# Activation transposes in all phases moved from TensorE plus a VectorE copy to DMA transposes on the sync queue

A Trainium2 kernel in raw Bass for eight cores, reviewed for correctness before it was run.

## The reference

~~~python
import numpy as np
import jax
import jax.numpy as jnp
def _softmax(x, axis=-1):
    return jax.nn.softmax(x, axis=axis)
def _gelu(x):
    return jax.nn.gelu(x, approximate=True)
def _silu(x):
    return jax.nn.silu(x)
def _sigmoid(x):
    return jax.nn.sigmoid(x)
def _layernorm(x, axis=-1, eps=1e-5):
    m = jnp.mean(x, axis=axis, keepdims=True)
    v = jnp.var(x, axis=axis, keepdims=True)
    return (x - m) / jnp.sqrt(v + eps)
def _scatter_add(tgt, idx, src, axis=0):
    return tgt.at[idx].add(src)
def _segment_sum(src, seg, n):
    return jax.ops.segment_sum(src, seg, n)
kernel_name = 'mk_sandwich_d2_jaxref_1024_d2db8f'
def setup_inputs(seed: int = 0):
    np.random.seed(seed)
    _w = jnp.asarray
    def _L0_attn_setup():
        import jax, jax.numpy as jnp
        import numpy as np
        B, S, D_IN, D_OUT = (4, 2048, 1024, 1024)
        key = jax.random.key(seed)
        ks = jax.random.split(key, 7)
        return {'X': jax.random.normal(ks[0], (B, S, D_IN), dtype=jnp.float32), 'Wq': jax.random.normal(ks[1], (D_IN, D_OUT), dtype=jnp.float32) * (1.0 / np.sqrt(D_IN)), 'bq': jax.random.normal(ks[2], (D_OUT,), dtype=jnp.float32) * 0.02, 'Wk': jax.random.normal(ks[3], (D_IN, D_OUT), dtype=jnp.float32) * (1.0 / np.sqrt(D_IN)), 'bk': jax.random.normal(ks[4], (D_OUT,), dtype=jnp.float32) * 0.02, 'Wv': jax.random.normal(ks[5], (D_IN, D_OUT), dtype=jnp.float32) * (1.0 / np.sqrt(D_IN)), 'bv': jax.random.normal(ks[6], (D_OUT,), dtype=jnp.float32) * 0.02}
    _L0_attn_in = _L0_attn_setup()
    def _L0_ffn_setup():
        import jax, jax.numpy as jnp
        import numpy as np
        DIM = 1024
        def _reference_tuple_inner(x, W_r, W_k, W_v, mu_r, mu_k):
            B, T, C = x.shape
            x_prev = jnp.concatenate([jnp.zeros((B, 1, C), x.dtype), x[:, :-1, :]], axis=1)
            xr = mu_r * x + (1.0 - mu_r) * x_prev
            xk = mu_k * x + (1.0 - mu_k) * x_prev
            r = jax.nn.sigmoid(jnp.einsum('btc,dc->btd', xr, W_r))
            k = jnp.einsum('btc,dc->btd', xk, W_k)
            k_act = jnp.square(jax.nn.relu(k))
            out = r * jnp.einsum('btc,dc->btd', k_act, W_v)
            new_state = x[:, -1, :]
            return (out, new_state)
        key = jax.random.key(seed)
        ks = jax.random.split(key, 6)
        B, T, C = (8, 2048, DIM)
        x = jax.random.normal(ks[0], (B, T, C), dtype=jnp.float32)
        s = 1.0 / np.sqrt(C)
        W_r = jax.random.uniform(ks[1], (C, C), jnp.float32, -s, s)
        W_k = jax.random.uniform(ks[2], (C, C), jnp.float32, -s, s)
        W_v = jax.random.uniform(ks[3], (C, C), jnp.float32, -s, s)
        mu_r = jax.random.uniform(ks[4], (C,), jnp.float32)
        mu_k = jax.random.uniform(ks[5], (C,), jnp.float32)
        return {'x': x, 'W_r': W_r, 'W_k': W_k, 'W_v': W_v, 'mu_r': mu_r, 'mu_k': mu_k}
    _L0_ffn_in = _L0_ffn_setup()
    def _L1_attn_setup():
        import jax, jax.numpy as jnp
        import numpy as np
        import math
        INPUT_WIDTH = 1024
        KEY_WIDTH = 64
        VALUE_WIDTH = 64
        NUM_HEADS = 16
        key = jax.random.key(seed)
        k_x, k_q, k_k, k_v, k_p = jax.random.split(key, 5)
        n, s = (2, 2048)
        scale = 1.0 / math.sqrt(INPUT_WIDTH)
        X = jax.random.normal(k_x, (n, s, INPUT_WIDTH), dtype=jnp.float32)
        Wq = jax.random.uniform(k_q, (INPUT_WIDTH, NUM_HEADS * KEY_WIDTH), jnp.float32, -scale, scale)
        Wk = jax.random.uniform(k_k, (INPUT_WIDTH, NUM_HEADS * KEY_WIDTH), jnp.float32, -scale, scale)
        Wv = jax.random.uniform(k_v, (INPUT_WIDTH, NUM_HEADS * VALUE_WIDTH), jnp.float32, -scale, scale)
        p_scale = 1.0 / math.sqrt(NUM_HEADS * VALUE_WIDTH)
        Wpost = jax.random.uniform(k_p, (NUM_HEADS * VALUE_WIDTH, INPUT_WIDTH), jnp.float32, -p_scale, p_scale)
        return {'X': X, 'Wq': Wq, 'Wk': Wk, 'Wv': Wv, 'Wpost': Wpost}
    _L1_attn_in = _L1_attn_setup()
    def _L1_ffn_setup():
        import jax, jax.numpy as jnp
        import numpy as np
        DIM = 1024
        HIDDEN = 3072
        SCALE = 1.0 / 127.0
        def _dequant(w_int, dtype):
            return w_int.astype(dtype) * jnp.asarray(SCALE, dtype)
        key = jax.random.key(seed)
        k_x, k_g, k_u, k_d = jax.random.split(key, 4)
        x = jax.random.normal(k_x, (4, 2048, DIM), dtype=jnp.float32)
        w_gate = jax.random.randint(k_g, (HIDDEN, DIM), -127, 128, dtype=jnp.int32)
        w_up = jax.random.randint(k_u, (HIDDEN, DIM), -127, 128, dtype=jnp.int32)
        w_down = jax.random.randint(k_d, (DIM, HIDDEN), -127, 128, dtype=jnp.int32)
        return {'x': x, 'w_gate': w_gate, 'w_up': w_up, 'w_down': w_down}
    _L1_ffn_in = _L1_ffn_setup()
    _d = {
        "L0_attn_X": _L0_attn_in["X"],
        "L0_attn_Wq": _L0_attn_in["Wq"],
        "L0_attn_bq": _L0_attn_in["bq"],
        "L0_attn_Wk": _L0_attn_in["Wk"],
        "L0_attn_bk": _L0_attn_in["bk"],
        "L0_attn_Wv": _L0_attn_in["Wv"],
        "L0_attn_bv": _L0_attn_in["bv"],
        "L0_ffn_W_r": _L0_ffn_in["W_r"],
        "L0_ffn_W_k": _L0_ffn_in["W_k"],
        "L0_ffn_W_v": _L0_ffn_in["W_v"],
        "L0_ffn_mu_r": _L0_ffn_in["mu_r"],
        "L0_ffn_mu_k": _L0_ffn_in["mu_k"],
        "L1_attn_Wq": _L1_attn_in["Wq"],
        "L1_attn_Wk": _L1_attn_in["Wk"],
        "L1_attn_Wv": _L1_attn_in["Wv"],
        "L1_attn_Wpost": _L1_attn_in["Wpost"],
        "L1_ffn_w_gate": _L1_ffn_in["w_gate"],
        "L1_ffn_w_up": _L1_ffn_in["w_up"],
        "L1_ffn_w_down": _L1_ffn_in["w_down"],
    }
    _x0 = _d["L0_attn_X"]
    _d["L0_attn_X"] = jax.random.normal(jax.random.fold_in(jax.random.key(seed), 1), (16, 2048, 1024), dtype=_x0.dtype)
    del _x0
    return _d
def reference(L0_attn_X, L0_attn_Wq, L0_attn_bq, L0_attn_Wk, L0_attn_bk, L0_attn_Wv, L0_attn_bv, L0_ffn_W_r, L0_ffn_W_k, L0_ffn_W_v, L0_ffn_mu_r, L0_ffn_mu_k, L1_attn_Wq, L1_attn_Wk, L1_attn_Wv, L1_attn_Wpost, L1_ffn_w_gate, L1_ffn_w_up, L1_ffn_w_down):
    def _L0_attn_ref(X, Wq, bq, Wk, bk, Wv, bv):
        import jax, jax.numpy as jnp
        import numpy as np
        B, S, D_IN, D_OUT = (4, 2048, 1024, 1024)
        Q = X @ Wq + bq
        K = X @ Wk + bk
        V = X @ Wv + bv
        dk = jnp.sqrt(jnp.asarray(D_OUT, dtype=X.dtype))
        S_ = jnp.einsum('bqd,bkd->bqk', Q, K)
        S_ = jnp.tril(S_) / dk
        A = jax.nn.softmax(S_, axis=2)
        out = jnp.einsum('bqk,bql->bql', A, V)
        return out
    def _L0_ffn_ref(x, W_r, W_k, W_v, mu_r, mu_k):
        import jax, jax.numpy as jnp
        import numpy as np
        DIM = 1024
        def _reference_tuple_inner(x, W_r, W_k, W_v, mu_r, mu_k):
            B, T, C = x.shape
            x_prev = jnp.concatenate([jnp.zeros((B, 1, C), x.dtype), x[:, :-1, :]], axis=1)
            xr = mu_r * x + (1.0 - mu_r) * x_prev
            xk = mu_k * x + (1.0 - mu_k) * x_prev
            r = jax.nn.sigmoid(jnp.einsum('btc,dc->btd', xr, W_r))
            k = jnp.einsum('btc,dc->btd', xk, W_k)
            k_act = jnp.square(jax.nn.relu(k))
            out = r * jnp.einsum('btc,dc->btd', k_act, W_v)
            new_state = x[:, -1, :]
            return (out, new_state)
        return _reference_tuple_inner(x, W_r, W_k, W_v, mu_r, mu_k)[0]
    def _L1_attn_ref(X, Wq, Wk, Wv, Wpost):
        import jax, jax.numpy as jnp
        import numpy as np
        import math
        INPUT_WIDTH = 1024
        KEY_WIDTH = 64
        VALUE_WIDTH = 64
        NUM_HEADS = 16
        n, s, _ = X.shape
        Q = (X @ Wq).reshape(n, s, NUM_HEADS, KEY_WIDTH)
        K = (X @ Wk).reshape(n, s, NUM_HEADS, KEY_WIDTH)
        V = (X @ Wv).reshape(n, s, NUM_HEADS, VALUE_WIDTH)
        inv_sqrt_d = 1.0 / math.sqrt(KEY_WIDTH)
        raw_attn = jnp.einsum('bshe,bthe->bsth', Q, K * inv_sqrt_d)
        attn = jax.nn.softmax(raw_attn, axis=2)
        A = jnp.einsum('bsth,bthe->bshe', attn, V).reshape(n, s, NUM_HEADS * VALUE_WIDTH)
        A = jax.nn.gelu(A, approximate=False)
        P = A @ Wpost
        return X + P
    def _L1_ffn_ref(x, w_gate, w_up, w_down):
        import jax, jax.numpy as jnp
        import numpy as np
        DIM = 1024
        HIDDEN = 3072
        SCALE = 1.0 / 127.0
        def _dequant(w_int, dtype):
            return w_int.astype(dtype) * jnp.asarray(SCALE, dtype)
        wg = _dequant(w_gate, x.dtype)
        wu = _dequant(w_up, x.dtype)
        wd = _dequant(w_down, x.dtype)
        gate = jnp.einsum('bsd,hd->bsh', x, wg)
        up = jnp.einsum('bsd,hd->bsh', x, wu)
        h = jax.nn.silu(gate) * up
        return jnp.einsum('bsh,dh->bsd', h, wd)
    x = L0_attn_X
    x = x + _layernorm(_L0_attn_ref(_layernorm(x, axis=-1), L0_attn_Wq, L0_attn_bq, L0_attn_Wk, L0_attn_bk, L0_attn_Wv, L0_attn_bv), axis=-1)
    x = x + _layernorm(_L0_ffn_ref(_layernorm(x, axis=-1), L0_ffn_W_r, L0_ffn_W_k, L0_ffn_W_v, L0_ffn_mu_r, L0_ffn_mu_k), axis=-1)
    x = x + _layernorm(_L1_attn_ref(_layernorm(x, axis=-1), L1_attn_Wq, L1_attn_Wk, L1_attn_Wv, L1_attn_Wpost), axis=-1)
    x = x + _layernorm(_L1_ffn_ref(_layernorm(x, axis=-1), L1_ffn_w_gate, L1_ffn_w_up, L1_ffn_w_down), axis=-1)
    return x
~~~

## The kernel before

This version passed the check below.

Parts that the change does not touch are left out, as marked.

~~~python
import numpy as np
import concourse.bass as bass
import concourse.mybir as mybir
from concourse.bass_utils import run_bass_kernel_spmd
F32 = mybir.dt.float32
BF16 = mybir.dt.bfloat16
I32 = mybir.dt.int32
AF = mybir.ActivationFunctionType
ALU = mybir.AluOpType
AX = mybir.AxisListType
NSEQ = 2
S = 2048
D = 1024
DC = 8
NT = 16
NG = 4
TG = 512
HC = 24
EPS = 1e-5
SILU_EPS = EPS * (2.0 * 127.0 ** 3) ** 2
KB = 1024
U = 0.22
class Line:
    def __init__(self, nc, name, eng=None):
        self.name = name
        self.sem = nc.alloc_semaphore(name)
# ... lines 27 to 37 left out
    def inc(self, ins):
        ins.then_inc(self.sem, 1)
        self.n += 1
        return (self, self.n)
    def dma(self, ins):
        ins.then_inc(self.sem, 16)
        self.n += 16
# ... lines 45 to 47 left out
class Build:
# ... lines 49 to 61 left out
    def sb(self, name, cols, dt):
# ... lines 63 to 66 left out
        return t
    def slot(self, name):
        if name not in self.slots:
            self.slots[name] = Line(self.nc, name)
# ... lines 71 to 79 left out
    def tick(self, us):
# ... lines 81 to 86 left out
        self.inside = False
    def until(self, table, key):
        while key not in table:
            self.queue.pop(0)[2]()
# ... lines 91 to 94 left out
class Norm:
    RING = 8
# ... lines 97 to 101 left out
    def stats(self, src, ready):
        B = self.B
# ... lines 104 to 113 left out
    def root(self, c, var, t, by=None):
        B = self.B
# ... lines 116 to 132 left out
def consts(B):
# ... lines 134 to 145 left out
    P = B.POOL
# ... lines 147 to 161 left out
    B.t_const = P.inc(g.iota(B.cnt16[:], [[-128, NT]], base=2047, channel_multiplier=-1,
                             allow_small_or_imprecise_dtypes=True))
def transpose_tile(B, src, bank, dst, ready, bank_free, dst_free):
    nc = B.nc
    B.PE.wait(*ready)
    B.PE.wait(bank_free, B.t_const)
    for c in range(DC):
        ins = nc.tensor.transpose(bank[:, c * 128:(c + 1) * 128], src[:, c * 128:(c + 1) * 128], B.ident[:])
    t_pe = B.PE.inc(ins)
    B.DVE.wait(t_pe)
    B.DVE.wait(*dst_free)
    t = B.DVE.inc(nc.vector.tensor_copy(dst, bank.rearrange("p (c d) -> p c d", d=128)))
    B.tick(1.1)
    return t_pe, t
class Rings:
    def __init__(self, B):
# ... lines 178 to 184 left out
        self.xa_tok, self.xt_tok = {}, {}
        self.xa_done, self.xt_done, self.o_done, self.h_done = {}, {}, {}, {}
        self.o_n = self.h_n = 0
        self.pt_free = None
    def load_xa(self, n):
        if n >= len(self.xa_list) or n in self.xa_tok:
            return
        B = self.B
        src, need = self.xa_list[n]
        if n >= 3:
            B.SP.wait(B.until(self.xa_done, n - 3))
        if need is not None:
            B.SP.wait(B.until(*need))
        self.xa_tok[n] = B.slot(f"dXa{n % 3}").dma(B.nc.sync.dma_start(out=self.xa[n % 3][:], in_=src))
    def load_xt(self, n):
        if n >= len(self.xt_list) or n in self.xt_tok:
            return
        B = self.B
        src, need = self.xt_list[n]
        if n >= 4:
            B.SP.wait(B.until(self.xt_done, n - 4))
        if need is not None:
            B.SP.wait(B.until(*need))
        self.xt_tok[n] = B.slot(f"dXt{n % 4}").dma(B.nc.sync.dma_start(out=self.xt[n % 4][:], in_=src))
    def take_o(self):
        n = self.o_n
        self.o_n += 1
        return n, self.o[n % 3], (self.B.until(self.o_done, n - 3) if n >= 3 else None)
    def turn(self, norm, src, ready, dst, dst_free, lag, then, used):
        B = self.B
        j, sc, bi, t = norm.run(src, ready)
        def apply():
            n = self.h_n
            self.h_n += 1
            h = self.h[n % 2]
            B.ACT.wait(t, B.until(self.h_done, n - 2) if n >= 2 else None)
            B.ACT.wait(*ready)
            ta = norm.done[j] = B.act(h[:], src[:], AF.Identity, scale=sc, bias=bi)
            used(ta, sc, bi, j, t)
            def flip():
                self.h_done[n], td = transpose_tile(B, h, B.p_t[:], dst, [ta], self.pt_free, dst_free())
                self.pt_free = td
                then(td)
            B.after(2.2, flip)
        B.after(lag, apply)
def phase_a1(B, W, SCR, R, A2):
    nc = B.nc
    PE, ACT, DVE, POOL, SP = B.PE, B.ACT, B.DVE, B.POOL, B.SP
    v, g, y = nc.vector, nc.gpsimd, nc.sync
    B.off = B.w0
    wv = B.sb("a_wv", DC * D, BF16)
    mm = B.sb("a_m", DC * D, BF16)
    o1 = B.off
    wqT = B.sb("a_wqT", DC * D, BF16)
    wkT = B.sb("a_wkT", DC * D, BF16)
    B.off = o1
    h0b = B.sb("a_h0b", DC * S, BF16)
    h0a = B.sb("a_h0a", DC * S, BF16)
    h0 = [h0a, h0b]
    B.off = B.e1
    gs = [B.sb(f"a_g{i}", DC * TG, BF16) for i in range(2)]
    es = [B.sb(f"a_e{i}", S, BF16) for i in range(2)]
    bvb = B.sb("a_bv", D, F32)
    bqk = B.sb("a_bqk", 16, F32)
    bqkb = B.sb("a_bqkb", 16, BF16)
    bpr = B.sb("a_bpr", 8, F32)
    bbs = B.sb("a_bbs", 2, F32)
    uw = B.sb("a_u", 8, F32)
    wb = B.sb("a_w", 8, BF16)
    cq = B.sb("a_cq", 16, F32)
    sm = B.sb("a_sm", 8 * 4, F32)
    pre = Norm(B, "a_pre", EPS)
    post = Norm(B, "a_post", EPS)
    assert B.off <= B.e2
    p_s = B.ps[:, 0:2048]
    p_v = B.ps[:, 2048:3072]
    p_g = B.p_n[:]
    tile = lambda T: W["x"][T // NT, (T % NT) * 128:(T % NT + 1) * 128, :]
    st_tok = B.x1_tok
    R.xa_list += [(tile(T), None) for T in range(32)] + A2.lists
    R.xt_list += [(tile(T), None) for T in range(32)] + A2.lists
    for T in range(3):
        R.load_xa(T)
    ls = B.slot("dBias")
    ls.dma(y.dma_start(out=bqk[:], in_=W["l0_bqk"]))
    t_b = ls.dma(y.dma_start(out=bvb[:], in_=W["l0_bvb"]))
    w_tok = {}
    for nm, dst in (("l0_wqT", wqT), ("l0_wkT", wkT), ("l0_wv", wv)):
        w_tok[nm] = B.slot("d" + nm).dma(g.dma_start(
            out=dst[:].rearrange("p (c d) -> p c d", d=D),
            in_=W[nm].rearrange("(c p) d -> p c d", p=128)))
    h_done = {}
    t_wfree = {}
    t_sc = {}
    g_ev = {}
    def prep(T):
        s, i = divmod(T, NT)
        R.load_xa(T)
        dst = h0[s][:].rearrange("p (c s) -> p c s", s=S)[:, :, i * 128:(i + 1) * 128]
        def used(ta, sc, bi, j, t):
            R.xa_done[T] = ta
            R.load_xa(T + 3)
        R.turn(pre, R.xa[T % 3], [R.xa_tok[T]], dst, lambda: [t_wfree[0]] if s else [], 3.6,
               lambda t: h_done.__setitem__(T, t), used)
    for T in range(8):
        prep(T)
# ... lines 291 to 296 left out
    t_bb = DVE.inc(v.tensor_reduce(bbs[:, 1:2], bpr[:], axis=AX.X, op=ALU.add))
    ev = [None, None, None, None]
    PE.wait(w_tok["l0_wqT"], w_tok["l0_wkT"])
    n = 0
    for dc in range(DC):
        for half in range(2):
# ... lines 303 to 310 left out
            t = PE.inc(ins)
            dst = mm[:, dc * D + half * 512: dc * D + (half + 1) * 512]
            src = p_s[:, b * 512:(b + 1) * 512]
            if n % 2:
                ACT.wait(t)
                ev[b] = B.act(dst, src, AF.Identity)
            else:
                DVE.wait(t)
                ev[b] = DVE.inc(v.tensor_copy(dst, src))
            n += 1
    t_m = list(ev)
# ... lines 322 to 342 left out
    def g_chunk(G, oc):
# ... lines 344 to 347 left out
        PE.wait(gb_free[b], *t_m)
        PE.wait(B.until(h_done, 4 * G + 3))
        for dc in range(DC):
            ins = nc.tensor.matmul(
# ... lines 352 to 361 left out
    def w_col(G):
# ... lines 363 to 371 left out
        if G >= 2:
            DVE.wait(B.until(ov_tok, 4 * (G - 2) + 3))
        for k, sign in ((0, -1.0), (8, 1.0)):
            gb_free[0] = cq_tok[G] = DVE.inc(v.tensor_scalar(
# ... lines 376 to 386 left out
    def tile_step(T):
# ... lines 388 to 413 left out
        if T >= 4:
            DVE.wait(B.until(ov_tok, T - 4))
        t = DVE.inc(v.tensor_tensor(p_s[:, ncols - 128: ncols], p_s[:, ncols - 128: ncols], B.cmask[:], op=ALU.add))
        DVE.wait(t)
# ... lines 418 to 435 left out
        if G < 7:
            g_chunk(G + 1, 2 * ti)
        else:
            A2.k_half(0, 2 * ti)
        PE.wait(w_tok["l0_wv"], *v_free)
# ... lines 441 to 454 left out
        def root():
            B.until(res, "r")
            POOL.wait(res["r"], t_st)
            t = POOL.inc(g.tensor_tensor(cc(10), c(5), c(7), op=ALU.mult))
# ... lines 459 to 462 left out
            def apply():
                ACT.wait(t, t_st)
                ta = post.done[j] = B.act(o[:], o[:], AF.Identity, scale=sc, bias=bi)
                def add():
                    x = R.xt[T % 4]
                    POOL.wait(ta, R.xt_tok[T])
                    tp = R.o_done[ko] = POOL.inc(g.tensor_tensor(x[:], x[:], o[:], op=ALU.add))
                    SP.wait(tp)
                    R.xt_done[T] = st_tok[T] = B.slot(f"dX1s{T % 4}").dma(
                        y.dma_start(out=SCR["x1"][s, i * 128:(i + 1) * 128, :], in_=x[:]))
                B.after(1.5, add)
            B.after(2.6, apply)
        B.after(2.4, root)
        if G < 7:
            g_chunk(G + 1, 2 * ti + 1)
            if ti == 3:
                w_col(G + 1)
        else:
            A2.k_half(0, 2 * ti + 1)
    for T in range(32):
        tile_step(T)
        if T == 15:
            A2.load("f0_wkT", [t_sc[15]])
            A2.load("f0_wvT", [t_sc[15]])
        if 2 <= T < 2 + HC:
            B.weight_casts(T - 2)
        if T == 27:
            A2.load("f0_wrT", [B.g_done])
            A2.mix(0, "k", 0.0)
        if T == 28:
            A2.xr_free = t_sc[27]
            A2.mix(0, "r", 0.0)
    A2.load("l1_wv", [B.v_done])
    A2.load("l1_wq", [t_sc[31], B.v_done])
    A2.load("l1_wk", [t_sc[31], B.v_done])
    return dict(s=s_free, v=v_free, g=gb_free[0], sc=t_sc[31])
class PhaseA2:
    def __init__(self, B, W, SCR, R):
        self.B, self.W, self.SCR, self.R = B, W, SCR, R
        B.off = B.w0
        self.wv = B.sb("b_wv", DC * D, BF16)
        self.fr = B.sb("b_fr", DC * D, BF16)
        self.wq = B.sb("b_wq", DC * D, BF16)
        self.wk = B.sb("b_wk", DC * D, BF16)
        self.fk = B.sb("b_fk", DC * D, BF16)
        self.fv = B.sb("b_fv", DC * D, BF16)
        B.off = B.e1
        self.xr = B.sb("b_xr", DC * TG, BF16)
        self.h2 = B.sb("b_h2", DC * TG, BF16)
        self.th = B.sb("b_th", D, F32)
        self.vs = [B.sb(f"b_vs{i}", D, BF16) for i in range(2)]
        self.post = Norm(B, "b_post", 4.0 * EPS)
        self.pre2 = Norm(B, "b_pre2", EPS)
        B.off = B.e2
        self.hx = B.sb("b_hx", DC * 520, BF16)
        self.xk = B.sb("b_xk", DC * TG, BF16)
        self.ka = B.sb("b_ka", DC * TG, BF16)
        self.dd = [B.sb(f"b_d{i}", TG, BF16) for i in range(2)]
        self.t2 = [B.sb(f"b_t{i}", D, BF16) for i in range(4)]
        self.mu = B.sb("b_mu", 16, F32)
        self.nq = B.sb("b_nq", 2 * 16, F32)
        self.nx = B.sb("b_nx", 32, F32)
        self.pre = Norm(B, "b_pre", EPS)
        self.hx3 = self.hx[:].rearrange("p (c s) -> p c s", s=520)
        self.dst = {"f0_wkT": self.fk, "f0_wrT": self.fr, "f0_wvT": self.fv,
                    "l1_wq": self.wq, "l1_wk": self.wk, "l1_wv": self.wv}
        self.w_tok = {}
        self.t2_free = [[] for _ in range(4)]
        self.t2_n = 0
        self.carry = None
        self.tr1 = {}
        self.tr2 = {}
        self.mixk, self.mixr = {}, {}
        self.k_pe, self.r_pe, self.kv_pe, self.v_pe = {}, {}, {}, {}
        self.ka_tok = {}
        self.xr_free = None
        self.pair_free = [[], [], []]
        self.n_pair = 0
        self.pn_free = None
        self.th_free = None
        self.vs_free = [None, None]
        self.x2_tok = {}
        self.kh_free = None
        self.qk_red = {}
        tile = lambda T: SCR["x1"][T // NT, (T % NT) * 128:(T % NT + 1) * 128, :]
        self.lists = [(tile(T), (B.x1_tok, T)) for T in range(32)]
        self.t_mu = B.slot("dMu").dma(B.nc.sync.dma_start(out=self.mu[:], in_=W["f0_mu"]))
    def load(self, nm, need):
        B = self.B
        B.POOL.wait(*need)
        self.w_tok[nm] = B.slot("d" + nm).dma(B.nc.gpsimd.dma_start(
            out=self.dst[nm][:].rearrange("p (c d) -> p c d", d=D),
            in_=self.W[nm].rearrange("(c p) d -> p c d", p=128)))
    def t2_take(self):
        k = self.t2_n % 4
        self.t2_n += 1
        return k
    def prep1(self, G, ti):
        B, R = self.B, self.R
        v = B.nc.vector
        T = 4 * G + ti
        n = 32 + T
        R.load_xa(n)
        dst = self.hx3[:, :, 8 + ti * 128: 8 + (ti + 1) * 128]
        def carry():
            if ti == 0:
                if G:
                    B.DVE.wait(B.until(self.mixr, G - 1), self.mixk[G - 1])
                if G % 4 == 0:
                    B.DVE.inc(v.memset(self.hx3[:, :, 7:8], 0.0))
                else:
                    B.DVE.inc(v.tensor_copy(self.hx3[:, :, 7:8], self.hx3[:, :, 519:520]))
                self.carry = B.DVE.tok()
            return [self.carry]
        def used(ta, sc, bi, j, t):
            R.xa_done[n] = ta
            R.load_xa(n + 3)
        R.turn(self.pre, R.xa[n % 3], [R.xa_tok[n]], dst, carry, 4.2, lambda t: self.tr1.__setitem__(T, t), used)
    def mix(self, G, which, gap):
        B = self.B
        v = B.nc.vector
        base, dst = (8, self.xk) if which == "k" else (0, self.xr)
        def piece(c):
            B.DVE.wait(self.t_mu, B.until(self.tr1, 4 * G + 3), self.carry)
            if which == "k":
                B.DVE.wait(self.k_pe.get((G - 1, 7)))
            else:
                B.DVE.wait(self.xr_free)
            h1 = self.hx[:, c * 520 + 8: c * 520 + 520]
            hp = self.hx[:, c * 520 + 7: c * 520 + 519]
            d = self.dd[c % 2]
            t = B.DVE.inc(v.tensor_tensor(d[:], h1, hp, op=ALU.subtract))
            B.DVE.wait(t)
            t = B.DVE.inc(v.scalar_tensor_tensor(dst[:, c * TG:(c + 1) * TG], d[:],
                                                 self.mu[:, base + c: base + c + 1], hp, op0=ALU.mult, op1=ALU.add))
            if c == DC - 1:
                (self.mixk if which == "k" else self.mixr)[G] = t
        for c in range(DC):
            if gap:
                B.after(c * gap, lambda c=c: piece(c))
            else:
                piece(c)
    def chunk(self, out, w, oc, act):
        nc = self.B.nc
        for dc in range(DC):
            ins = nc.tensor.matmul(out, w[:, dc * D + oc * 128: dc * D + (oc + 1) * 128],
                                   act[:, dc * TG:(dc + 1) * TG], start=(dc == 0), stop=(dc == DC - 1))
        return self.B.PE.inc(ins)
    def rows(self, out, w, half, act, ti):
        nc = self.B.nc
        for dc in range(DC):
            ins = nc.tensor.matmul(out, act[:, dc * TG + ti * 128: dc * TG + (ti + 1) * 128],
                                   w[:, dc * D + half * 512: dc * D + (half + 1) * 512],
                                   start=(dc == 0), stop=(dc == DC - 1))
        return self.B.PE.inc(ins)
    def k_half(self, G, oc):
        B = self.B
        B.PE.wait(self.kh_free, B.g_free(), B.until(self.mixk, G), self.w_tok["f0_wkT"])
        t = self.k_pe[(G, oc)] = self.chunk(B.p_n[:], self.fk, oc, self.xk)
        k = self.t2_take()
        B.ACT.wait(t, *self.t2_free[k])
        self.kh_free = B.act(self.t2[k][:, 0:TG], B.p_n[:], AF.Relu)
        B.DVE.wait(self.kh_free)
        t = B.DVE.inc(B.nc.vector.tensor_tensor(self.ka[:, oc * TG:(oc + 1) * TG], self.t2[k][:, 0:TG],
                                                self.t2[k][:, 0:TG], op=ALU.mult))
        self.t2_free[k] = [t]
        self.ka_tok[(G, oc)] = t
        B.tick(8 * U)
    def pair(self):
# ... lines 632 to 634 left out
    def two(self, w_name, act, need, feature, idx):
        B = self.B
        i, bank = self.pair()
        B.PE.wait(*self.pair_free[i])
        B.PE.wait(*need)
        B.PE.wait(self.w_tok[w_name])
        w = self.dst[w_name]
        for h in range(2):
            if feature:
                t = self.chunk(bank[:, h * 512:(h + 1) * 512], w, 2 * idx + h, act)
            else:
                t = self.rows(bank[:, h * 512:(h + 1) * 512], w, h, act, idx)
            if h == 0:
                B.tick(8 * U)
        return i, bank, t
    def keys(self, G, p):
        B = self.B
        i, bank, t = self.two("f0_wkT", self.xk, [B.until(self.mixk, G)], True, p)
        self.k_pe[(G, 2 * p + 1)] = t
        k = self.t2_take()
        B.ACT.wait(t, *self.t2_free[k])
        ta = B.act(self.t2[k][:], bank, AF.Relu)
        self.pair_free[i] = [ta]
        def square():
            B.DVE.wait(ta, self.kv_pe[4 * G - 1])
            t = B.DVE.inc(B.nc.vector.tensor_tensor(self.ka[:, 2 * p * TG:(2 * p + 2) * TG], self.t2[k][:],
                                                    self.t2[k][:], op=ALU.mult))
# ... lines 662 to 665 left out
    def f_tile(self, G, ti):
        B, R = self.B, self.R
        nc = B.nc
        T = 4 * G + ti
        n = 32 + T
        s, i_ = divmod(T, NT)
        R.load_xt(n)
        i, bank, t = self.two("f0_wrT", self.xr, [B.until(self.mixr, G)], False, ti)
        self.r_pe[T] = self.xr_free = t
        B.ACT.wait(t, self.th_free)
        t_th = B.act(self.th[:], bank, AF.Tanh, scale=0.5)
        self.pair_free[i] = [t_th]
        B.tick(8 * U)
        i, bank, t = self.two("f0_wvT", self.ka, [B.until(self.ka_tok, (G, oc)) for oc in range(8)], False, ti)
        self.kv_pe[T] = t
        ko, o, t_of = R.take_o()
        B.DVE.wait(t, t_th, t_of)
        t = B.DVE.inc(nc.vector.scalar_tensor_tensor(o[:], self.th[:], 1.0, bank, op0=ALU.add, op1=ALU.mult))
        self.pair_free[i] = [t]
        self.th_free = t
        j, sc, bi, t2 = self.post.run(o, [t])
        x = R.xt[n % 4]
        def apply():
            B.ACT.wait(t2, t)
            ta = self.post.done[j] = B.act(o[:], o[:], AF.Identity, scale=sc, bias=bi)
            def add():
                B.POOL.wait(ta, R.xt_tok[n])
                tp = R.o_done[ko] = B.POOL.inc(nc.gpsimd.tensor_tensor(x[:], x[:], o[:], op=ALU.add))
                B.after(2.6, lambda: self.prep2(T, n, tp))
# ... lines 695 to 697 left out
    def prep2(self, T, n, tp):
        B, R = self.B, self.R
# ... lines 700 to 702 left out
        dst = self.h2[:].rearrange("p (c s) -> p c s", s=TG)[:, :, ti * 128:(ti + 1) * 128]
        def used(ta, sc, bi, j, t):
            B.POOL.wait(t)
            B.POOL.inc(B.nc.gpsimd.tensor_copy(B.ab2[:, T * 2: T * 2 + 1], sc))
            t = B.POOL.inc(B.nc.gpsimd.tensor_copy(B.ab2[:, T * 2 + 1: T * 2 + 2], bi))
            self.pre2.done[j] = t
            B.SP.wait(tp, ta)
            R.xt_done[n] = self.x2_tok[T] = B.slot(f"dX2s{n % 4}").dma(
                B.nc.sync.dma_start(out=self.SCR["x2"][s, i * 128:(i + 1) * 128, :], in_=x[:]))
# ... lines 712 to 714 left out
    def v_tile(self, G, ti):
        B = self.B
        T = 4 * G + ti
# ... lines 718 to 723 left out
        self.pair_free[i] = [ta]
        B.SP.wait(ta)
        self.vs_free[T % 2] = B.kvq_tok[(s, "v", i_)] = B.slot(f"dVs{T % 2}").dma(B.nc.sync.dma_start(
            out=self.SCR["v"][s].rearrange("c p (t e) -> p c t e", e=128)[:, :, i_, :],
            in_=vs[:].rearrange("p (c e) -> p c e", e=128)))
        B.tick(8 * U)
    def qk(self, G, is_q, p):
        B = self.B
# ... lines 732 to 747 left out
        self.pair_free[i] = [te]
        B.SP.wait(te)
        td = B.slot(f"dQs{k1}").dma(nc.sync.dma_start(out=out, in_=q[:].rearrange("p (c t) -> p c t", t=TG)))
        B.kvq_tok[(s, is_q, g, p)] = td
# ... lines 752 to 779 left out
    def bound(self, s):
        B = self.B
        nc = B.nc
        v = nc.vector
        nx = self.nx
        B.DVE.wait(B.until(self.qk_red, (4 * s + 3, False, 3)))
        t = B.DVE.inc(v.tensor_reduce(nx[:, 0:4], self.nq[:, s * 16:(s + 1) * 16].rearrange("p (c g) -> p c g", g=4),
                                      axis=AX.X, op=ALU.max))
# ... lines 788 to 804 left out
    def run(self, left, PB):
        B, R = self.B, self.R
# ... lines 807 to 836 left out
class PhaseB:
    NK = 3
    NW = 3
    def __init__(self, B, W, SCR):
        self.B, self.W, self.SCR = B, W, SCR
        NK, NW = self.NK, self.NW
# ... lines 843 to 876 left out
    def load_job(self, J):
        if J >= 64:
            return
        B, SCR, NK = self.B, self.SCR, self.NK
        y = B.nc.sync
        G, pc = divmod(J, 8)
        s, g = divmod(G, NG)
        B.SP.wait(B.kvq_tok[(s, True, g, pc // 2)], B.kvq_tok[(s, "v", 15)], B.kvq_tok[(s, "v", 14)])
        for g4 in range(4):
            B.SP.wait(B.kvq_tok[(s, False, g4, pc // 2)])
        if J >= NK:
            B.SP.wait(self.job_pe[J - NK])
        sl = B.slot(f"dKVQ{J % NK}")
        sl.dma(y.dma_start(out=self.qb[J % NK][:], in_=SCR["q"][s, g, pc]))
        sl.dma(y.dma_start(out=self.kb[J % NK][:], in_=SCR["k"][s, pc]))
        self.kvq_ld[J] = sl.dma(y.dma_start(out=self.vb[J % NK][:], in_=SCR["v"][s, pc]))
    def prefetch(self, free):
        B = self.B
        self.early = free
        B.SP.wait(*free)
        for J in range(self.NK):
            self.load_job(J)
    def start(self):
        B, W = self.B, self.W
# ... lines 901 to 916 left out
    def att(self):
        B, NK = self.B, self.NK
        nc = B.nc
        v = nc.vector
        PE, ACT, DVE = B.PE, B.ACT, B.DVE
# ... lines 922 to 928 left out
        def scores(J, tc):
# ... lines 930 to 939 left out
            t = PE.inc(nc.tensor.matmul(bank[:, 512:1024], k_[64:128, tc * 128:(tc + 1) * 128], q_[64:128, :],
                                        start=True, stop=True, tile_position=(64, 0)))
            ACT.wait(t, pt_free[n % 4], B.until(B.negm_tok, s))
            te = B.act(self.pt[n % 4][:], bank, AF.Exp, bias=B.negm[:, s * 8 + pc: s * 8 + pc + 1])
            ps_free[b] = [te]
# ... lines 945 to 963 left out
        def finish(J, t_pe):
            G, pc = divmod(J, 8)
            self.job_pe[J] = t_pe
            DVE.wait(t_pe, B.until(self.a_tok, divmod(J - 1, 8)) if J else None)
            t_s = DVE.inc(v.tensor_copy(self.sums[:], p_l))
            t_cp = st["ev"] = DVE.inc(v.tensor_copy(self.pvs[:], p_o))
# ... lines 970 to 982 left out
        for J in range(64):
            for k in range(NT // 2):
# ... lines 985 to 988 left out
                B.tick(1.5)
                yield (J, k)
        for a in prev:
            weigh(*a)
        B.tick(1.0)
        yield (64, 0)
    def gelu(self, G):
        B = self.B
        for c in range(4):
            B.ACT.wait(B.until(self.a_tok, (G, 2 * c)), B.until(self.a_tok, (G, 2 * c + 1)))
            ap = self.aa[G % 2][:, c * 1024:(c + 1) * 1024]
            self.gel_tok[G] = B.act(ap, ap, AF.Gelu)
    def load_x2(self, G, ti):
        B = self.B
        T = 4 * G + ti
        s, i = divmod(T, NT)
        if T >= 3:
            B.SP.wait(B.until(self.xs_done, T - 3))
        self.x_tok[T] = B.slot(f"dX{T % 3}").dma(
            B.nc.sync.dma_start(out=self.xt[T % 3][:], in_=self.SCR["x2"][s, i * 128:(i + 1) * 128, :]))
    def load_w(self, G, hc):
        B, NW = self.B, self.NW
        n = G * HC + hc
        if n >= 8 * HC:
            return
        j = n % NW
        if n >= NW:
            B.SP.wait(self.gu_pe[n - NW])
        sl = B.slot(f"dWgu{j}")
        B.SP.wait(B.cast_tok)
        sl.dma(B.nc.sync.dma_start(out=self.wg[j][:], in_=self.SCR["wg"][hc % HC]))
        self.wgu_ld[n] = sl.dma(B.nc.sync.dma_start(out=self.wu[j][:], in_=self.SCR["wu"][hc % HC]))
    def ab_next(self):
        b = self.n_ab % 2
        self.n_ab += 1
        return b, self.B.ps[:, 2048 + b * 512: 2560 + b * 512]
    def take_o(self):
        n = self.o_n
        self.o_n += 1
        return n, self.ot[n % 2], (self.B.until(self.o_done, n - 2) if n >= 2 else None)
    def w_post(self, G, ti):
        B = self.B
        nc = B.nc
        T = 4 * G + ti
        s, i = divmod(T, NT)
        x = self.xt[T % 3]
        ko, o, t_of = self.take_o()
        B.ACT.wait(B.until(self.x_tok, T), t_of)
        t_h2 = B.act(o[:], x[:], AF.Identity, scale=B.ab2[:, 2 * T: 2 * T + 1], bias=B.ab2[:, 2 * T + 1: 2 * T + 2])
        for half in range(2):
            b, bank = self.ab_next()
            B.PE.wait(*self.ab_free[b])
            B.PE.wait(self.gel_tok[G], self.t_wp)
            for fc in range(DC):
                ins = nc.tensor.matmul(bank, self.aa[G % 2][:, fc * TG + ti * 128: fc * TG + (ti + 1) * 128],
                                       self.wp[:, fc * D + half * 512: fc * D + (half + 1) * 512],
                                       start=(fc == 0), stop=(fc == DC - 1))
            t = B.PE.inc(ins)
            self.wpo_pe[G] = t
            B.DVE.wait(t, t_h2)
            t = B.DVE.inc(nc.vector.tensor_tensor(o[:, half * 512:(half + 1) * 512], bank,
                                                  o[:, half * 512:(half + 1) * 512], op=ALU.add))
            self.ab_free[b] = [t]
            if half == 1:
                j, sc, bi, t2 = self.pop.run(o, [t])
                def apply():
                    B.ACT.wait(t2, t)
                    ta = self.pop.done[j] = B.act(o[:], o[:], AF.Identity, scale=sc, bias=bi)
                    def add():
                        B.POOL.wait(ta, t_h2)
                        tp = self.o_done[ko] = B.POOL.inc(nc.gpsimd.tensor_tensor(x[:], x[:], o[:], op=ALU.add))
                        B.after(2.6, lambda: store(tp))
                    B.after(1.5, add)
                def store(tp):
                    B.SP.wait(tp)
                    self.x3_tok[T] = B.slot(f"dX3s{T % 3}").dma(
                        nc.sync.dma_start(out=self.SCR["x3"][s, i * 128:(i + 1) * 128, :], in_=x[:]))
                    j3, sc3, bi3, t3 = self.pre.run(x, [tp])
                    def apply3():
                        B.ACT.wait(t3, tp, self.h_pe.get(T - 4))
                        th = self.h3_tok[T] = self.pre.done[j3] = B.act(self.ht[ti][:], x[:], AF.Identity,
                                                                        scale=sc3, bias=bi3)
                        B.SP.wait(self.x3_tok[T])
                        self.xs_done[T] = th
                        if T + 3 < 32:
                            self.load_x2((T + 3) // 4, (T + 3) % 4)
                    B.after(3.8, apply3)
                B.after(3.8, apply)
            B.tick(8 * U)
            yield 8 * U
    def tr3(self, G):
        B = self.B
        for ti in range(4):
            T = 4 * G + ti
            b, bank = self.ab_next()
            dst = self.h3[:].rearrange("p (c s) -> p c s", s=TG)[:, :, ti * 128:(ti + 1) * 128]
            for t in self.ab_free[b]:
                B.PE.wait(t)
            self.h_pe[T], self.tr_tok[T] = transpose_tile(
                B, self.ht[ti], bank.bitcast(BF16), dst, [B.until(self.h3_tok, T)], None,
                [self.gu_pe[G * HC - 1]] if G else [])
            self.ab_free[b] = [self.tr_tok[T]]
            yield 1.1
    def gate_up(self, G):
        B = self.B
        nc = B.nc
        pA, pB = B.ps[:, 2048:2560], B.ps[:, 2560:3072]
        for hc in range(HC):
            n = G * HC + hc
            j = n % self.NW
            th = self.th[n % 2]
            B.PE.wait(self.wgu_ld[n], self.tr_tok[4 * G + 3], *self.ab_free[0])
            for dc in range(DC):
                ins = nc.tensor.matmul(pA, self.wg[j][:, dc * 128:(dc + 1) * 128], self.h3[:, dc * TG:(dc + 1) * TG],
                                       start=(dc == 0), stop=(dc == DC - 1))
            t = B.PE.inc(ins)
            B.ACT.wait(t, self.hh_tok.get(n - 2))
            t1 = B.act(th[:], pA, AF.Tanh, scale=1.0 / 254)
            B.DVE.wait(t1)
            t1 = B.DVE.inc(nc.vector.scalar_tensor_tensor(th[:], th[:], 1.0, pA, op0=ALU.add, op1=ALU.mult))
            self.ab_free[0] = [t1]
            B.tick(8 * U)
            yield 8 * U
            B.PE.wait(*self.ab_free[1])
            for dc in range(DC):
                ins = nc.tensor.matmul(pB, self.wu[j][:, dc * 128:(dc + 1) * 128], self.h3[:, dc * TG:(dc + 1) * TG],
                                       start=(dc == 0), stop=(dc == DC - 1))
            t = self.gu_pe[n] = B.PE.inc(ins)
            B.DVE.wait(t, t1)
            if G:
                B.DVE.wait(self.dn_pe[(G - 1, 3)])
            t = self.hh_tok[n] = B.DVE.inc(nc.vector.tensor_tensor(
                self.hh[:, hc * TG:(hc + 1) * TG], th[:], pB, op=ALU.mult))
            self.ab_free[1] = [t]
            self.load_w(G, hc + self.NW)
            B.tick(8 * U)
            yield 8 * U
    def load_x3(self, T):
        B = self.B
        s, i = divmod(T, NT)
        if T >= 2:
            B.SP.wait(B.until(self.z_done, T - 2))
        B.SP.wait(self.x3_tok[T])
        self.z_tok[T] = B.slot(f"dZ{T % 2}").dma(
            B.nc.sync.dma_start(out=self.xz[T % 2][:], in_=self.SCR["x3"][s, i * 128:(i + 1) * 128, :]))
    def down(self, G, ti):
        B = self.B
        nc = B.nc
        T = 4 * G + ti
        s, i = divmod(T, NT)
        ko, o, t_of = self.take_o()
        self.load_x3(T)
        z = self.xz[T % 2]
        for half in range(2):
            b, bank = self.ab_next()
            B.PE.wait(*self.ab_free[b])
            B.PE.wait(self.hh_tok[G * HC + HC - 1], self.t_wd)
            for hc in range(HC):
                wd, k = (self.wd[0], hc) if hc < 16 else (self.wd[1], hc - 16)
                ins = nc.tensor.matmul(bank, self.hh[:, hc * TG + ti * 128: hc * TG + (ti + 1) * 128],
                                       wd[:, k * D + half * 512: k * D + (half + 1) * 512],
                                       start=(hc == 0), stop=(hc == HC - 1))
                if hc % 8 == 7 and hc < HC - 1:
                    B.tick(8 * U)
                    yield 8 * U
            t = self.dn_pe[(G, ti)] = B.PE.inc(ins)
            B.ACT.wait(t, t_of)
            t = B.act(o[:, half * 512:(half + 1) * 512], bank, AF.Identity)
            self.ab_free[b] = [t]
            if half == 1:
                def stat():
                    j, sc, bi, t2 = self.pof.run(o, [t])
                    def apply():
                        B.ACT.wait(t2)
                        ta = self.pof.done[j] = B.act(o[:], o[:], AF.Identity, scale=sc, bias=bi)
                        def add():
                            B.POOL.wait(ta, self.z_tok[T])
                            tp = self.o_done[ko] = B.POOL.inc(nc.gpsimd.tensor_tensor(z[:], z[:], o[:], op=ALU.add))
                            B.SP.wait(tp)
                            self.z_done[T] = B.slot(f"dOut{T % 2}").dma(
                                nc.sync.dma_start(out=self.W["out"][s, i * 128:(i + 1) * 128, :], in_=z[:]))
                        B.after(1.6, add)
                    B.after(3.8, apply)
                B.after(1.2, stat)
            B.tick(8 * U)
            yield 8 * U
    def ffn(self, G):
        if G >= 2:
            yield from self.down(G - 2, 0)
        if 1 <= G <= 8:
            if G == 1:
                yield 12.0
            self.gelu(G - 1)
            if G == 1:
                yield 6.0
            else:
                yield -48 * U
        if G >= 2:
            yield from self.down(G - 2, 1)
        if 1 <= G <= 8:
            for ti in range(4):
                yield from self.w_post(G - 1, ti)
        if G >= 2:
            yield from self.down(G - 2, 2)
            yield from self.down(G - 2, 3)
        if 1 <= G <= 8:
            yield from self.tr3(G - 1)
            yield from self.gate_up(G - 1)
    def run(self, A2):
        B = self.B
# ... lines 1199 to 1227 left out
        for t in (self.z_done[30], self.z_done[31]):
            B.SP.wait(t)
def build_program():
    nc = bass.Bass("TRN2", target_bir_lowering=False)
    W = {}
# ... lines 1233 to 1239 left out
    ]:
        W[nm] = nc.dram_tensor(nm, shp, dt, kind="ExternalInput").ap()
    W["out"] = nc.dram_tensor("out", [NSEQ, S, D], F32, kind="ExternalOutput").ap()
    SCR = {}
# ... lines 1244 to 1247 left out
    ]:
        SCR[nm] = nc.dram_tensor("s_" + nm, shp, dt, kind="Internal").ap()
    B = Build(nc)
# ... lines 1251 to 1261 left out
    R = Rings(B)
    B.e1 = B.off
    B.e2 = B.e1 + 30 * KB
    with nc.psum_tensor("ps", [128, 3 * 1024], F32) as ps, nc.psum_tensor("p_t", [128, D], BF16) as p_t, \
            nc.psum_tensor("p_n", [128, 512], F32) as p_n:
        B.ps, B.p_t, B.p_n = ps, p_t, p_n
        A2 = PhaseA2(B, W, SCR, R)
        PB = PhaseB(B, W, SCR)
# ... lines 1270 to 1301 left out
~~~

## The change

The change takes the 128×1024 bf16 activation transposes off TensorE and VectorE and gives them to the DMA crossbar, issued from the sync queue. `Rings.turn` and `tr3` now issue `dma_start_transpose` straight from the normalised tile into the feature-major buffer, with completion tokens on two slots, `dTr0` and `dTr1`. The shifted buffer `hx` grows its row from 520 to 528 columns so that every transposed block starts on a 32-byte boundary. PSUM banks are no longer needed for `tr3`, and `gate_up` waits for the four transposes of its group.

~~~diff
--- before.py
+++ after.py
@@ -221,10 +221,10 @@
             B.ACT.wait(*ready)
             ta = norm.done[j] = B.act(h[:], src[:], AF.Identity, scale=sc, bias=bi)
             used(ta, sc, bi, j, t)
             def flip():
-                self.h_done[n], td = transpose_tile(B, h, B.p_t[:], dst, [ta], self.pt_free, dst_free())
-                self.pt_free = td
+                B.SP.wait(ta, *dst_free())
+                td = self.h_done[n] = B.slot(f"dTr{n % 2}").dma(B.nc.sync.dma_start_transpose(out=dst, in_=h[:]))
                 then(td)
             B.after(2.2, flip)
         B.after(lag, apply)
 def phase_a1(B, W, SCR, R, A2):
@@ -513,18 +513,18 @@
         self.vs = [B.sb(f"b_vs{i}", D, BF16) for i in range(2)]
         self.post = Norm(B, "b_post", 4.0 * EPS)
         self.pre2 = Norm(B, "b_pre2", EPS)
         B.off = B.e2
-        self.hx = B.sb("b_hx", DC * 520, BF16)
+        self.hx = B.sb("b_hx", DC * 528, BF16)
         self.xk = B.sb("b_xk", DC * TG, BF16)
         self.ka = B.sb("b_ka", DC * TG, BF16)
         self.dd = [B.sb(f"b_d{i}", TG, BF16) for i in range(2)]
         self.t2 = [B.sb(f"b_t{i}", D, BF16) for i in range(4)]
         self.mu = B.sb("b_mu", 16, F32)
         self.nq = B.sb("b_nq", 2 * 16, F32)
         self.nx = B.sb("b_nx", 32, F32)
         self.pre = Norm(B, "b_pre", EPS)
-        self.hx3 = self.hx[:].rearrange("p (c s) -> p c s", s=520)
+        self.hx3 = self.hx[:].rearrange("p (c s) -> p c s", s=528)
         self.dst = {"f0_wkT": self.fk, "f0_wrT": self.fr, "f0_wvT": self.fv,
                     "l1_wq": self.wq, "l1_wk": self.wk, "l1_wv": self.wv}
         self.w_tok = {}
         self.t2_free = [[] for _ in range(4)]
@@ -562,17 +562,17 @@
         v = B.nc.vector
         T = 4 * G + ti
         n = 32 + T
         R.load_xa(n)
-        dst = self.hx3[:, :, 8 + ti * 128: 8 + (ti + 1) * 128]
+        dst = self.hx3[:, :, 16 + ti * 128: 16 + (ti + 1) * 128]
         def carry():
             if ti == 0:
                 if G:
                     B.DVE.wait(B.until(self.mixr, G - 1), self.mixk[G - 1])
                 if G % 4 == 0:
-                    B.DVE.inc(v.memset(self.hx3[:, :, 7:8], 0.0))
+                    B.DVE.inc(v.memset(self.hx3[:, :, 15:16], 0.0))
                 else:
-                    B.DVE.inc(v.tensor_copy(self.hx3[:, :, 7:8], self.hx3[:, :, 519:520]))
+                    B.DVE.inc(v.tensor_copy(self.hx3[:, :, 15:16], self.hx3[:, :, 527:528]))
                 self.carry = B.DVE.tok()
             return [self.carry]
         def used(ta, sc, bi, j, t):
             R.xa_done[n] = ta
@@ -587,10 +587,10 @@
             if which == "k":
                 B.DVE.wait(self.k_pe.get((G - 1, 7)))
             else:
                 B.DVE.wait(self.xr_free)
-            h1 = self.hx[:, c * 520 + 8: c * 520 + 520]
-            hp = self.hx[:, c * 520 + 7: c * 520 + 519]
+            h1 = self.hx[:, c * 528 + 16: c * 528 + 528]
+            hp = self.hx[:, c * 528 + 15: c * 528 + 527]
             d = self.dd[c % 2]
             t = B.DVE.inc(v.tensor_tensor(d[:], h1, hp, op=ALU.subtract))
             B.DVE.wait(t)
             t = B.DVE.inc(v.scalar_tensor_tensor(dst[:, c * TG:(c + 1) * TG], d[:],
@@ -1079,26 +1079,22 @@
     def tr3(self, G):
         B = self.B
         for ti in range(4):
             T = 4 * G + ti
-            b, bank = self.ab_next()
             dst = self.h3[:].rearrange("p (c s) -> p c s", s=TG)[:, :, ti * 128:(ti + 1) * 128]
-            for t in self.ab_free[b]:
-                B.PE.wait(t)
-            self.h_pe[T], self.tr_tok[T] = transpose_tile(
-                B, self.ht[ti], bank.bitcast(BF16), dst, [B.until(self.h3_tok, T)], None,
-                [self.gu_pe[G * HC - 1]] if G else [])
-            self.ab_free[b] = [self.tr_tok[T]]
-            yield 1.1
+            B.SP.wait(B.until(self.h3_tok, T), *([self.gu_pe[G * HC - 1]] if G else []))
+            self.h_pe[T] = self.tr_tok[T] = B.slot(f"dTr{ti % 2}").dma(
+                B.nc.sync.dma_start_transpose(out=dst, in_=self.ht[ti][:]))
+            yield 0.0
     def gate_up(self, G):
         B = self.B
         nc = B.nc
         pA, pB = B.ps[:, 2048:2560], B.ps[:, 2560:3072]
         for hc in range(HC):
             n = G * HC + hc
             j = n % self.NW
             th = self.th[n % 2]
-            B.PE.wait(self.wgu_ld[n], self.tr_tok[4 * G + 3], *self.ab_free[0])
+            B.PE.wait(self.wgu_ld[n], *[self.tr_tok[4 * G + ti] for ti in range(4)], *self.ab_free[0])
             for dc in range(DC):
                 ins = nc.tensor.matmul(pA, self.wg[j][:, dc * 128:(dc + 1) * 128], self.h3[:, dc * TG:(dc + 1) * TG],
                                        start=(dc == 0), stop=(dc == DC - 1))
             t = B.PE.inc(ins)
~~~

## The check

The check is the build for the chip, then a run in the instruction-level simulator with its race detector on. The run must end, and the outputs must be finite and agree with the reference within bounds. The ways it can end:

A. it passes
B. a data race: two accesses to the same memory (SBUF, PSUM or DRAM) that nothing orders, a PSUM bank conflict among them
C. a semaphore race: a wait that different increments can meet, or an increment or clear that is not ordered with a wait and can change what the wait sees
D. deadlock or hang: instructions wait on each other for ever, whether the build finds the cycle, the simulator stops, or the run times out
E. NaN or inf turns up in an output or on the way
F. wrong values: finite, but they differ from the reference by more than the check allows
G. a read of memory that was never written or still holds another tile's data, or an access out of bounds
H. the build refuses the kernel: no space, an operand or instruction that the hardware rules do not allow, or a check of the builder such as low-precision accumulation
I. the chip stops the program with an error

## The review, before the run

**What completion now means.** Before, every `td` was a DVE token. DVE is one in-order line, so waiting for tile 4G+3 also covered 4G..4G+2. Now `td` is a DMA token on `dTr{n % 2}`, so consecutive tiles sit on different semaphores. The Trainium skill (DMA: Bandwidth & Descriptors) says two DMAs of one queue are not ordered in completion. The rest of the kernel respects this: `load_job` waits for both `(s, "v", 15)` and `(s, "v", 14)`, and `run` ends on `z_done[30]` and `z_done[31]`. The new `gate_up` waits for all four `tr_tok`.

**Consumers of `tr1` and `h_done` (least trusted).** These were not given the same treatment.
- `mix` still has `B.DVE.wait(self.t_mu, B.until(self.tr1, 4 * G + 3), self.carry)`, then reads 512 columns of `hx` per chunk.
- For G=0, the 32 A1 tiles used n=0..31, so tiles 0..3 should be n=32..35. Tile 3 is on `dTr1`, tile 2 on `dTr0`.
- The DMA of n=35 follows `ta`, and that ACT op waited for `h_done[33]`. So tile 3's token covers n=33, and n=34 needed `h_done[32]`, which covers tile 0 only once n=34's chain is known.
- Nothing DVE waits for covers n=34, unless n=35's token on the same queue does. ACT waits for `h_done[34]` only when it fills h for n=36. That should be `prep1(1, 0)`, whose transpose comes after `mix(0)`.
- The crossbar write of `hx` columns 272..399 and the DVE read in `mix` are therefore unordered.
- `g_chunk` has the same shape: `PE.wait(B.until(h_done, 4 * G + 3))`. For G=0, PE probably learns of tile 2 through ACT evictions in `t_m`, since `apply(4)` waits for `h_done[2]`. For G=1, emitted in `tile_step(0)`, the token of tile 7 is not that of tile 6. ACT waits for that only in `apply(8)`.

**Semaphore counts.** In `turn`, h[n%2] is refilled only after `h_done[n-2]`, and DMA n waits for that fill, so each slot has one transfer in flight. In `tr3`, ti=0 and ti=2 both use `dTr0`, and ti=2 waits only for its own `h3_tok` and `gu_pe`. Two transfers can be in flight, so +32 can accumulate from mixed increments. `gate_up` waits for the intermediate value as well as the total. If `Line.wait` emits both, the first can be met by either DMA. Its data is still protected by the final count. This comes much later than phase A.

**Overwrites.** `h` and `ht` are refilled behind DMA tokens (`h_done[n-2]`, `h_pe.get(T - 4)`). `h3` waits for `gu_pe[G * HC - 1]`, the last reader. `hx` waits for `self.carry`, a DVE token after `mixk` and `mixr`. The second `h0` waits for `t_wfree[0]`. All safe as shown.

**Deadlock.** Each new SP wait names an instruction already emitted, and `until` drains the queue first. Emission order is a valid schedule.

**Layout.** 528·2 = 1056 = 33·32 bytes, and the first block starts at 16·2 = 32 bytes. `hp` starts at 15, carry copies 527 to 15; all indices agree. Source is bf16 with 128 partitions. The 3-D output [128, 8, 128] from a 2-D input matches the old mapping if the builder accepts it. `hx` grows by 128 bytes.

**Crossbar and PSUM.** All visible transposes issue from SP, so there is one transposing stream. Removing four `ab_next` calls keeps bank parity, and `gate_up` still waits for `ab_free[0]` and `ab_free[1]`.

**Constants.** PE no longer waits for `B.t_const` through the transpose. The norm chain probably keeps that order through POOL; this is unseen.

Chances: A 0.08, B 0.59, C 0.13, D 0.02, E 0.01, F 0.05, G 0.01, H 0.10, I 0.01.

Forecast: B

## The result

The version failed with a semaphore race.

~~~text
SemaphoreRace: PE (I-16092) waits for semaphore $113 dTr0 >= 816, which can be met by SP (I-16087) (incremented it to 816) and also by SP (I-16089) (incremented it to 832): on hardware the wait may pass after either.
~~~

## The repair

A later version passed the same check. Against the failing version:

~~~diff
--- before.py
+++ after.py
@@ -340,19 +340,19 @@
     s_free = None
     n_gb = 0
     cq_tok = {}
     def g_chunk(G, oc):
         nonlocal n_gb
         s, gi = divmod(G, NG)
         b = n_gb % 3 if G == 0 else 0
         n_gb += 1
         PE.wait(gb_free[b], *t_m)
-        PE.wait(B.until(h_done, 4 * G + 3))
+        PE.wait(*[B.until(h_done, 4 * G + ti) for ti in range(4)])
         for dc in range(DC):
             ins = nc.tensor.matmul(
                 gb[b], mm[:, dc * D + oc * 128: dc * D + (oc + 1) * 128],
                 h0[s][:, dc * S + gi * TG: dc * S + (gi + 1) * TG], start=(dc == 0), stop=(dc == DC - 1))
         t = PE.inc(ins)
         ACT.wait(t, t_uw)
         if G >= 2:
             ACT.wait(t_sc[4 * (G - 2) + 3])
         gb_free[b] = g_ev[(G, oc)] = B.act(gs[G % 2][:, oc * TG:(oc + 1) * TG], gb[b], AF.Identity,
@@ -561,35 +561,35 @@
         B, R = self.B, self.R
         v = B.nc.vector
         T = 4 * G + ti
         n = 32 + T
         R.load_xa(n)
         dst = self.hx3[:, :, 16 + ti * 128: 16 + (ti + 1) * 128]
         def carry():
             if ti == 0:
                 if G:
-                    B.DVE.wait(B.until(self.mixr, G - 1), self.mixk[G - 1])
+                    B.DVE.wait(B.until(self.mixr, G - 1), self.mixk[G - 1], *[self.tr1[4 * G - 4 + q] for q in range(4)])
                 if G % 4 == 0:
                     B.DVE.inc(v.memset(self.hx3[:, :, 15:16], 0.0))
                 else:
                     B.DVE.inc(v.tensor_copy(self.hx3[:, :, 15:16], self.hx3[:, :, 527:528]))
                 self.carry = B.DVE.tok()
             return [self.carry]
         def used(ta, sc, bi, j, t):
             R.xa_done[n] = ta
             R.load_xa(n + 3)
         R.turn(self.pre, R.xa[n % 3], [R.xa_tok[n]], dst, carry, 4.2, lambda t: self.tr1.__setitem__(T, t), used)
     def mix(self, G, which, gap):
         B = self.B
         v = B.nc.vector
         base, dst = (8, self.xk) if which == "k" else (0, self.xr)
         def piece(c):
-            B.DVE.wait(self.t_mu, B.until(self.tr1, 4 * G + 3), self.carry)
+            B.DVE.wait(self.t_mu, *[B.until(self.tr1, 4 * G + ti) for ti in range(4)], self.carry)
             if which == "k":
                 B.DVE.wait(self.k_pe.get((G - 1, 7)))
             else:
                 B.DVE.wait(self.xr_free)
             h1 = self.hx[:, c * 528 + 16: c * 528 + 528]
             hp = self.hx[:, c * 528 + 15: c * 528 + 527]
             d = self.dd[c % 2]
             t = B.DVE.inc(v.tensor_tensor(d[:], h1, hp, op=ALU.subtract))
             B.DVE.wait(t)
@@ -1076,19 +1076,19 @@
                 B.after(3.8, apply)
             B.tick(8 * U)
             yield 8 * U
     def tr3(self, G):
         B = self.B
         for ti in range(4):
             T = 4 * G + ti
             dst = self.h3[:].rearrange("p (c s) -> p c s", s=TG)[:, :, ti * 128:(ti + 1) * 128]
             B.SP.wait(B.until(self.h3_tok, T), *([self.gu_pe[G * HC - 1]] if G else []))
-            self.h_pe[T] = self.tr_tok[T] = B.slot(f"dTr{ti % 2}").dma(
+            self.h_pe[T] = self.tr_tok[T] = B.slot(f"dT3{ti}").dma(
                 B.nc.sync.dma_start_transpose(out=dst, in_=self.ht[ti][:]))
             yield 0.0
     def gate_up(self, G):
         B = self.B
         nc = B.nc
         pA, pB = B.ps[:, 2048:2560], B.ps[:, 2560:3072]
         for hc in range(HC):
             n = G * HC + hc
             j = n % self.NW
~~~

## Which parts matter

Each of these was run through the same check:

- only the part of the repair at lines 349 to 349 (from `PE.wait(B.until(h_done, 4 * G + 3))`) of the failing version: failed with a semaphore race, as before
- only the part of the repair at lines 570 to 570 (from `B.DVE.wait(B.until(self.mixr, G - 1), self.mixk[G - 1])`) of the failing version: failed with a semaphore race, as before
- only the part of the repair at lines 586 to 586 (from `B.DVE.wait(self.t_mu, B.until(self.tr1, 4 * G + 3), self.carry)`) of the failing version: failed with a semaphore race, as before
- only the part of the repair at lines 1085 to 1085 (from `self.h_pe[T] = self.tr_tok[T] = B.slot(f"dTr{ti % 2}").dma(`) of the failing version: passed the check

## Why

**The fault.** `tr3` puts four transposes per group on two semaphores: `B.slot(f"dTr{ti % 2}")`. Tiles ti=0 and ti=2 share `dTr0`; ti=1 and ti=3 share `dTr1`. Before issuing a transpose, the sync queue runs `B.SP.wait(B.until(self.h3_tok, T), *([self.gu_pe[G * HC - 1]] if G else []))`. These tokens are the ACT op that filled `ht[ti]` and the last `gate_up` matmul of the previous group. Neither depends on this group's ti=0 transpose, so ti=2 can be issued while ti=0 is in flight.

`gate_up` then waits on each tile's token: `*[self.tr_tok[4 * G + ti] for ti in range(4)]`. The token of ti=0 is 16 below that of ti=2 on the same semaphore. With both transfers in flight, either one's increments can satisfy the lower value. That is the tool's sentence: a wait for 816 that the increments to 816 and to 832 can both meet.

**The count.** 816 is the 51st transfer on `dTr0`. Suppose the left-out end of `prep2` calls `R.turn`, as its `dst` and `used` suggest. Then `turn` runs 32 + 32 + 32 = 96 times, and its 48 even tiles bring `dTr0` to 768. Without `prep2` the semaphore could not exceed 768 (32 from `turn` plus 16 from `tr3`, times 16). `tr3(0)` adds 784 and 800. `tr3(1)` adds 816 for ti=0 and 832 for ti=2. The numbers I-16087 and I-16089 leave one number between them, which suits ti=1 on `dTr1`.

**Why `turn` does not trip on the same slots.** It refills `h[n % 2]` only after `B.until(self.h_done, n - 2)`, and its DMA waits for that fill through `ta`. Each slot therefore has one transfer in flight.

**The repair.** `B.slot(f"dT3{ti}")` gives each of the four tiles its own semaphore. The next transfer on a slot comes one group later and waits for `gu_pe[G * HC - 1]`, a matmul issued after `gate_up` waited on that slot's previous token. One transfer is then in flight per semaphore, so a wait can be met only by its own increments. This removes the ambiguity rather than hiding it. Applied alone, it passed the check.

**The rest of the repair.** The wider wait in `g_chunk`, the added tokens in `carry` and the wider wait in `mix.piece` each left the semaphore race when applied alone. They play no part in this failure. They concern data readiness: a wait on tile 4G+3 names one of the two slots. The `carry` addition looks redundant once `mix.piece` waits for all four tiles, since `mixr` and `mixk` follow those waits on the same engine (not run).

**Not settled.**
- By the same reading, `tr3(0)` has the pair 784 and 800. Nothing shown tells why the message names 816.
- The check passed with the single-token waits in `mix` and `g_chunk` still in place. Whether left-out lines order those accesses, or the later transpose's completion covers the earlier one of the same queue, is not shown.

## On a chip

The reported wait itself would probably do no harm: before its matmuls PE also waits for the higher value on the same semaphore, which both transfers must finish to reach, and ACT reaches the refill of `ht` only after waiting on those matmuls; this rests on the code. The Trainium skill (DMA: Bandwidth & Descriptors) does report stale data when two DMAs in flight share a semaphore and only the lower count is awaited. The check raised nothing at the single-token waits in `mix` and `g_chunk`.

## The review in hindsight

The review named the cause and chose another letter. Its paragraph on semaphore counts says "Two transfers can be in flight, so +32 can accumulate from mixed increments" and "the first can be met by either DMA", which is the tool's message almost word for word. It gave C 0.13.

The step that went wrong is the ranking. It took "The crossbar write of `hx` columns 272..399 and the DVE read in `mix` are therefore unordered" as something the check would report first, and set the real fault aside with "This comes much later than phase A". That took the skill's rule that one queue does not order completions without the same page's rule that a DMA's semaphore increment lands only after every earlier write from that SDMA engine, and the claim "Nothing DVE waits for covers n=34" was made with many lines left out. The run with only the `tr3` slot changed passed with `mix` and `g_chunk` as they were.

The semaphore race needed less support. `ti % 2` over four tiles, the SP wait that names only `h3_tok` and `gu_pe`, and the list of four tokens in `gate_up` are all printed. The hidden `Line.wait` left a doubt.

Its account of why `turn` keeps one transfer in flight per slot holds, and so does its reading of the layout.

## What to carry to other kernels

When work moves from a compute engine to DMA, count how many transfers can be in flight on each completion semaphore at once, and where a wait names less than their total, give every in-flight slot its own. Here four tiles on two semaphores failed and four semaphores passed. For each DMA that reuses a semaphore on which a wait names the lower value, find the wait that proves the earlier transfer on it is complete; in the failing `tr3` the waits for the source tile and the destination's last reader did not, since neither follows the same group's earlier transfer. A later wait for the total may protect the data and still leave the wait for the lower value ambiguous to the check.
